# A change to a kernel

A Trainium2 kernel in Tile for eight cores. Each change is traced through the code before it is run; then its result is given, and at the end why.

## The inputs

From the reference program:

~~~python
kernel_name = 'mk_xattn_ffn_d1_seqx_r2_be86ed'
~~~

The reference program's inputs, by name, type and shape, before any split over the cores:

~~~text
x: bfloat16 [2, 2048, 512]
ctx_1024: bfloat16 [2, 77, 512]
mask_Bx1x1xS2_ff1: bfloat16 [2, 1, 1, 77]
L0_xattn_wq: bfloat16 [512, 512]
L0_xattn_bq: bfloat16 [512]
L0_xattn_wk: bfloat16 [512, 512]
L0_xattn_bk: bfloat16 [512]
L0_xattn_wv: bfloat16 [512, 512]
L0_xattn_bv: bfloat16 [512]
L0_xattn_wo: bfloat16 [512, 512]
L0_xattn_bo: bfloat16 [512]
L0_ffn_w_q: bfloat16 [512, 2048]
L0_ffn_bn_gamma: bfloat16 [2048]
L0_ffn_bn_beta: bfloat16 [2048]
L0_ffn_keys: bfloat16 [8, 128, 2, 128]
L0_ffn_down_embed: bfloat16 [16384, 512]
L0_ffn_up_embed: bfloat16 [16384, 512]
~~~

## The kernel

This version passes the check below. Parts that the changes do not touch are left out, as marked.

~~~python
import concourse.bass as bass
import concourse.tile as tile
from concourse import mybir
F32 = mybir.dt.float32
F32R = mybir.dt.float32r
BF = mybir.dt.bfloat16
U16 = mybir.dt.uint16
U32 = mybir.dt.uint32
ALU = mybir.AluOpType
ACT = mybir.ActivationFunctionType
AX = mybir.AxisListType
GROUPS = [list(range(8))]
# ... lines 13 to 18 left out
def kernel(tc, ins, outs):
    nc = tc.nc
    x_d = ins["x"][0]
    ctx_d = ins["ctx_1024"][0]
    mask_d = ins["mask_Bx1x1xS2_ff1"]
    wd_d, wu_d = ins["L0_ffn_down_embed"], ins["L0_ffn_up_embed"]
    out = outs[0]
    NT, H, S2 = 4, 16, 77
    ND = 320
    HSLOT = 22
    from contextlib import ExitStack
    with ExitStack() as st:
        cp = st.enter_context(tc.sbuf_pool(name="const", bufs=1))
        wk = st.enter_context(tc.sbuf_pool(name="work", bufs=2))
        ps = st.enter_context(tc.psum_pool(name="ps", bufs=1))
        big = st.enter_context(tc.sbuf_pool(name="big", bufs=1))
        class At:
            def __init__(self, start, end):
                self.o, self.end = start, end
            def tile(self, shape, dt, name, **kw):
                n = 1
                for v in shape[1:]:
                    n *= v
                n = -(-n * {BF: 2, U16: 2}.get(dt, 4) // 32) * 32
                t = big.tile(shape, dt, name=name, tag=name, offset=self.o)
                self.o += n
                assert self.o <= self.end, (name, self.o, self.end)
                return t
        GEND = 128 * ND * 2
        SOFF = GEND + HSLOT * 4 * ND * 2
        XOFF = SOFF + 3 * 4096
        HEND = XOFF
        ap = At(GEND, HEND)
        def over(shape, dt, name, offset):
            return big.tile(shape, dt, name=name, tag=name, offset=offset)
        QOFF, KOFF = 32768, 65536
        cnt = [0, 0]
        def psA(shape, dt=F32):
            cnt[0] += 1
            if cnt[0] % 5 < 3:
                return ps.tile(shape, dt, name="psA", tag="psA", bufs=3)
            return ps.tile(shape, dt, name="psG", tag="psG", bufs=2)
        def psB(shape, dt=F32):
            return ps.tile(shape, dt, name="psB", tag="psB", bufs=2)
        nc.scalar.preload_act_table_set("natural_log_exp_and_others")
        x_sb = over([128, NT, 512], BF, "x_sb", XOFF)
        xv = x_d.rearrange("(j p) d -> p j d", p=128)
        nc.sync.dma_start(out=x_sb[:, 0:2, :], in_=xv[:, 0:2, :])
        ctx_sb = ap.tile([S2, 512], BF, name="ctx_sb")
# ... lines 68 to 95 stand in the diff
            nc.sync.dma_start(out=wqb[:, k, :], in_=wq_v[:, k, :])
        keys_sb = ap.tile([128, 8, 256], BF, name="keys_sb")
        nc.sync.dma_start(out=keys_sb[:], in_=ins["L0_ffn_keys"].rearrange("h k p d -> k h (p d)"))
        ident = cp.tile([128, 128], BF, name="ident")
        nc.gpsimd.memset(ident[:], 1.0)
        nc.gpsimd.affine_select(out=ident[:], in_=ident[:], pattern=[[-1, 128]], compare_op=ALU.is_equal, fill=0.0, base=0, channel_multiplier=1)
        ones = cp.tile([128, 128], BF, name="ones")
        nc.vector.memset(ones[:], 1.0)
        epst = cp.tile([128, 1], F32, name="epst")
        nc.vector.memset(epst[:], 1e-5)
        iota8 = cp.tile([128, 8], F32, name="iota8")
        nc.gpsimd.iota(iota8[:], pattern=[[1, 8]], base=0, channel_multiplier=0, allow_small_or_imprecise_dtypes=True)
        nm = ap.tile([128, NT, 128], BF, name="nm")
        nc.gpsimd.memset(nm[:], 0.0)
        identf = cp.tile([128, 128], F32, name="identf")
        nc.gpsimd.tensor_copy(identf[:], ident[:])
        selc = ap.tile([128, 4], F32, name="selc")
        nc.vector.tensor_reduce(selc[:], ident[:].rearrange("p (q g) -> p g q", g=32)[:, 0:4, :], axis=AX.X, op=ALU.add)
        sel = ap.tile([128, 4, S2], BF, name="sel")
        nc.vector.tensor_copy(sel[:], selc[:].unsqueeze(2).to_broadcast([128, 4, S2]))
        def ln_stats(mv, j, xin):
            st6 = wk.tile([128, 6], F32, name="st6", bufs=4)
            nc.vector.bn_stats(st6[:], xin)
            nc.vector.bn_aggr(mv[:, j, :], st6[:])
# ... lines 120 to 129 stand in the diff
            for j in (2 * jj, 2 * jj + 1):
                xn = ap.tile([128, 512], BF, name="xn%d" % j)
                nc.vector.tensor_scalar(xn[:], x_sb[:, j, :], mv1[:, j, 0:1], rs1[:, j:j + 1], ALU.subtract, ALU.mult)
                pt = psB([128, 4, 128], BF)
# ... lines 134 to 222 stand in the diff
        for p in range(2):
            for hh in range(2):
                pt = psB([128, 4, 128], BF)
# ... lines 226 to 282 stand in the diff
            s1 = wk.tile([128, 8], F32, name="s1")
            s2 = wk.tile([128, 8], F32, name="s2")
            s3 = wk.tile([128, 8], F32, name="s3")
            mm = wk.tile([128, 8], F32, name="mm")
            yy = wk.tile([128, 8], F32, name="yy")
            iy = wk.tile([128, 8], U32, name="iy")
            nc.vector.tensor_reduce(s1[:], av[:, :, :, :, 1], axis=AX.XY, op=ALU.add)
            nc.vector.tensor_tensor(tm[:], av[:, :, :, :, 1], av[:, :, :, :, 1], ALU.mult)
            nc.vector.tensor_reduce(s3[:], av[:, :, :, :, 2], axis=AX.XY, op=ALU.add)
            nc.vector.tensor_reduce(s2[:], tm[:], axis=AX.XY, op=ALU.add)
            nc.vector.tensor_scalar(s1[:], s1[:], 1.0 / 16, None, ALU.mult)
            nc.vector.scalar_tensor_tensor(s2[:], s2[:], 256.0, s3[:], ALU.mult, ALU.add)
            nc.vector.tensor_tensor(mm[:], s1[:], s1[:], ALU.mult)
            nc.vector.scalar_tensor_tensor(s2[:], s2[:], 1.0 / 4096, mm[:], ALU.mult, ALU.subtract)
            nc.vector.tensor_scalar(s2[:], s2[:], 0.0, 1e-5, ALU.max, ALU.add)
            nc.vector.tensor_scalar(iy[:], s2[:].bitcast(U32), 1, None, ALU.logical_shift_right)
            nc.vector.tensor_scalar(yy[:].bitcast(U32), iy[:], -1.0, float(0x5F3759DF), ALU.mult, ALU.add)
            for _ in range(3):
                nc.vector.tensor_tensor(mm[:], yy[:], yy[:], ALU.mult)
                nc.vector.scalar_tensor_tensor(mm[:], mm[:], -0.5, s2[:], ALU.mult, ALU.mult)
                nc.vector.scalar_tensor_tensor(yy[:], mm[:], 1.5, yy[:], ALU.add, ALU.mult)
            for p in range(2):
                sl = slice(p * 8 + hh * 4, p * 8 + hh * 4 + 4)
                v4 = slice(p * 4, p * 4 + 4)
                nc.vector.tensor_tensor(bnA[:, sl], yy[:, v4], colT[:, sl], ALU.mult)
                nc.vector.tensor_tensor(bnB[:, sl], s1[:, v4], bnA[:, sl], ALU.mult)
                nc.vector.tensor_tensor(bnB[:, sl], colT[:, 16 + p * 8 + hh * 4:16 + p * 8 + hh * 4 + 4], bnB[:, sl], ALU.subtract)
        ks = over([128, 16, 128], F32R, "ks", KOFF + 8192)
        bcol = cp.tile([128, 16], F32R, name="bcol")
        brow2 = over([1, 16, 128], F32R, "brow2", 0)
        onesr = over([1, 128], F32R, "onesr", 8192)
        def norm(hh):
            nc.vector.tensor_copy(bcol[:, hh * 4:hh * 4 + 4], bnB[:, hh * 4:hh * 4 + 4])
            nc.vector.tensor_copy(bcol[:, 8 + hh * 4:8 + hh * 4 + 4], bnB[:, 8 + hh * 4:8 + hh * 4 + 4])
            for i, e in enumerate(halves[hh]):
                if i % 2:
                    nc.scalar.activation(ks[:, e, :], keysT[:, e, :], ACT.Identity, scale=bnA[:, e:e + 1])
                else:
                    nc.vector.tensor_scalar(ks[:, e, :], keysT[:, e, :], bnA[:, e:e + 1], None, ALU.mult)
        def bias_rows():
            nc.scalar.copy(onesr[:], ones[0:1, :])
            for p in range(2):
                for hh in range(2):
                    pq = ps.tile([1, 4, 128], F32, name="psA", tag="psA", bufs=3)
                    e0 = p * 8 + hh * 4
# ... lines 328 to 333 stand in the diff
            pq = ps.tile([128, 4, 128], F32, name="psA", tag="psA", bufs=3)
            e0 = p * 8 + hh * 4
            if j:
                nc.tensor.matmul(pq[:], onesr[:], brow2[:, e0:e0 + 4, :], start=True, stop=False)
            for h in range(4):
                e = e0 + h
                nc.tensor.matmul(pq[:, h, :], q2[:, e, j * 128:(j + 1) * 128], ks[:, e, :], start=not j, stop=False if not j else h == 3)
                if not j:
                    nc.tensor.matmul(pq[:, h, :], bcol[:, e:e + 1].to_broadcast([128, 128]), keysT[:, e, :], start=False, stop=True)
            return pq
        def maxes(pq, m8, i8, p):
            for h in range(4):
                nc.vector.max(m8[:, p, h, :], pq[:, h, :])
                nc.vector.max_index(i8[:, p, h, :], m8[:, p, h, :], pq[:, h, :])
                yield 0.4, 0
        def m8i8():
            return wk.tile([128, 2, 4, 8], F32, name="m8"), wk.tile([128, 2, 4, 8], U16, name="i8")
        def decode(j, hh, m8, i8):
            if8 = wk.tile([128, 2, 4, 8], F32, name="if8")
            nc.vector.tensor_copy(if8[:], i8[:])
            asc = wk.tile([128, 4, 8, 8], F32, name="asc")
            nc.vector.tensor_tensor(asc[:], m8[:, 0].unsqueeze(3).to_broadcast([128, 4, 8, 8]),
                                    m8[:, 1].unsqueeze(2).to_broadcast([128, 4, 8, 8]), ALU.add)
            s8 = wk.tile([128, 4, 8], F32, name="s8")
            p8 = wk.tile([128, 32], U16, name="p8")
# ... lines 359 to 364 left out
            pij = wk.tile([128, 2, 32], U16, name="pij")
            nc.vector.tensor_scalar(pij[:, 0, :], p8[:], 3, None, ALU.logical_shift_right)
            nc.vector.tensor_scalar(pij[:, 1, :], p8[:], 7, None, ALU.bitwise_and)
            pf = wk.tile([128, 2, 32], F32, name="pf")
            nc.vector.tensor_copy(pf[:], pij[:])
            eq = wk.tile([128, 64, 8], F32, name="eq")
            nc.vector.tensor_tensor(eq[:], pf[:].rearrange("p i s -> p (i s)").unsqueeze(2).to_broadcast([128, 64, 8]),
                                    iota8[:].unsqueeze(1).to_broadcast([128, 64, 8]), ALU.is_equal)
            yield 0.9, 0
            eqv = eq[:].rearrange("p (h s) k -> p h s k", s=8)
            nc.vector.tensor_tensor(eqv, eqv, if8[:].rearrange("p i h k -> p (i h) k").unsqueeze(2).to_broadcast([128, 8, 8, 8]), ALU.mult)
            dp = dups[j]
            nc.vector.tensor_reduce(dp[:, 0:2, hh * 32:hh * 32 + 32], eq[:].rearrange("p (i s) k -> p i s k", i=2), axis=AX.X, op=ALU.add)
            if j < 2:
                nc.vector.scalar_tensor_tensor(idx_all[:, j, hh * 32:hh * 32 + 32], dp[:, 0, hh * 32:hh * 32 + 32], 128.0, dp[:, 1, hh * 32:hh * 32 + 32], ALU.mult, ALU.add)
            yield 1.3, 0
            th = wk.tile([128, 4, 8], F32, name="th")
            t3 = wk.tile([128, 4, 8], F32, name="t3")
            nc.vector.tensor_tensor(th[:], s8[:], s8[:, :, 0:1].to_broadcast([128, 4, 8]), ALU.subtract)
            nc.scalar.activation(th[:], th[:], ACT.Tanh, scale=0.5)
            nc.vector.tensor_scalar(t3[:], th[:], -1.0, 1.0, ALU.mult, ALU.add)
            yield 0.2, 0
            nc.vector.reciprocal(t3[:], t3[:])
            nc.vector.scalar_tensor_tensor(th[:], th[:], 1.0, t3[:], ALU.add, ALU.mult)
            ssum = wk.tile([128, 4], F32, name="ssum")
# ... lines 390 to 397 stand in the diff
                pass
        for _ in decode(0, 0, m8, i8):
            pass
        gp = st.enter_context(tc.sbuf_pool(name="gath", bufs=4))
        oh = st.enter_context(tc.sbuf_pool(name="oneh", bufs=2))
        o_sb = over([128, NT, 512], BF, "o_sb", XOFF)
        identz = cp.tile([128, 128], BF, name="identz")
        nc.gpsimd.memset(identz[:], 0.0)
        nc.gpsimd.tensor_tensor(identz[:, 64:128], ident[:, 0:64], ident[:, 64:128], ALU.add)
        iotaM = cp.tile([128, 128, 8], BF, name="iotaM")
        nc.gpsimd.iota(iotaM[:], pattern=[[1, 128], [0, 8]], base=0, channel_multiplier=0, allow_small_or_imprecise_dtypes=True)
        idxr = cp.tile([128, 32], U32, name="idxr")
        gater = cp.tile([128, 32], F32, name="gater")
        G = over([128, 128, ND], BF, "G", 0)
        GS = 8
        NG = 12
        acc = {}
        def group(g):
            if g < 8:
                return g * GS, idx_all[:, 0, :], dups[0][:, 2, :], x2g[:, 0, :], ident, 0, g == 0, g == 7
            return (g - 8) * GS, idxr[:], gater[:], x2g[:, 1, :], identz, 1, g == 8, g == 11
        gds, gus, hvs, avs, dgs = {}, {}, {}, {}, {}
        def gather(n):
            g, k = n // 16, n % 16
            s0, idx = group(g)[:2]
            if k < 8:
                t = gp.tile([128, 512], BF, name="gd", bufs=5)
                src = wd_d
                gds[n] = t
            else:
                t = gp.tile([128, 512], BF, name="gu", bufs=8)
                src = wu_d
                gus[n] = t
            c = s0 + k % 8
            nc.gpsimd.indirect_dma_start(out=t[:], out_offset=None, in_=src[:, :], in_offset=bass.IndirectOffsetOnAxis(ap=idx[:, c:c + 1], axis=0))
        def dot(n):
            g, k = n // 16, n % 16
# ... lines 435 to 441 stand in the diff
            nc.scalar.activation(scr[:], scr[:], ACT.Identity, accum_out=hvs[g][:, k:k + 1])
        def act_g(g):
            avs[g] = wk.tile([128, GS], F32, name="av_")
            nc.scalar.activation(avs[g][:], hvs[g][:], ACT.Gelu_apprx_tanh)
        def av_g(g):
            s0, _, gates = group(g)[:3]
            nc.vector.tensor_tensor(avs[g][:], avs[g][:], gates[:, s0:s0 + GS], ALU.mult)
        def diag(g, k):
            dg = gp.tile([128, 128], BF, name="dg", bufs=4)
            nc.scalar.activation(dg[:], group(g)[4][:], ACT.Identity, scale=avs[g][:, k:k + 1])
            dgs[g, k] = dg
        def mm_up(g, k):
            _, _, _, _, _, a, first, last = group(g)
            if first and k == 0:
                acc[a] = ps.tile([128, 512], F32, name="acc", tag="acc", bufs=1)
            nc.tensor.matmul(acc[a][:], dgs.pop((g, k))[:], gus.pop(16 * g + 8 + k)[:], start=(first and k == 0), stop=(last and k == 7))
            if last and k == 7:
                r = slice(0, 128) if a == 0 else slice(64, 128)
                nc.vector.tensor_tensor(o_sb[r, a, :], acc[a][r, :], x1[r, a, :], ALU.add)
        def gate(j, nt, t0):
            dp = dups[j]
            nc.vector.tensor_copy(dp[:, :, 64:128], dp[:, :, 0:64])
            pt = ps.tile([128, 3, 128], F32, name="psG", tag="psG", bufs=2)
            for i in range(3):
                nc.tensor.transpose(pt[:, i, :], dp[:, i, :], identf[:])
            yield 0.3, 0.5
            S = oh.tile([128, 3, 64], BF, name="S")
            hn = nt // 2
            nc.vector.tensor_copy(S[0:64, :, :hn], pt[0:64, :, 0:hn])
            nc.vector.tensor_copy(S[64:128, :, :hn], pt[64:128, :, hn:nt])
            yield 0.5, 0
            prev = None
            for p0 in range(0, hn + 8, 8):
                if p0 < hn:
                    U = oh.tile([128, 128, 8], BF, name="U")
                    V = oh.tile([128, 128, 8], BF, name="V")
                    bc = [S[:, i, p0:p0 + 8].unsqueeze(1).to_broadcast([128, 128, 8]) for i in range(3)]
                    nc.vector.tensor_tensor(U[:], iotaM[:], bc[0], ALU.is_equal)
                    yield 0.6, 0
                    nc.vector.tensor_tensor(V[:], iotaM[:], bc[1], ALU.is_equal)
                    nc.vector.tensor_tensor(V[:], V[:], bc[2], ALU.mult)
                    yield 1.2, 0
                if prev is not None:
                    for q in range(2):
                        pgs = [ps.tile([128, 4, 128], F32, name="psG", tag="psG", bufs=2) for a in range(2)]
                        for p in range(4):
                            for a in range(2):
                                r = slice(64 * a, 64 * a + 64)
# ... lines 490 to 496 stand in the diff
            bn(1)
            norm(1)
            yield 3.5, 0
            units = [(0, 1)] + [(j, hh) for j in (1, 2, 3) for hh in range(2)]
            halfs = [(j, hh, p) for j, hh in units for p in range(2)]
            nxt = sims(*halfs[0])
            bias_rows()
            yield 0, 0.4
            for i, (j, hh, p) in enumerate(halfs):
                pq, nxt = nxt, (sims(*halfs[i + 1]) if i + 1 < len(halfs) else None)
                if p == 0:
                    m8, i8 = m8i8()
                yield 0, 0.4
                yield from maxes(pq, m8, i8, p)
                if p == 1:
                    yield from decode(j, hh, m8, i8)
                    if (j, hh) == (1, 1):
# ... lines 514 to 523 left out
        def stream(name):
            ns[0] += 1
            return over([128, 4, 512], BF, "%s%d" % (name, ns[0]), SOFF + 4096 * (ns[0] % 3))
        def hidden(i):
            c, r = chunks[i]
            dT = stream("dT")
            nc.sync.dma_start(out=dT[:].rearrange("p i e -> p (i e)"), in_=dT_all[c, r])
            h = over([128, 4, ND], BF, "H%d" % i, GEND + (i % HSLOT) * 4 * ND * 2)
            for il in range(4):
                ph = psB([128, ND])
                for k in range(4):
                    nc.tensor.matmul(ph[:], dT[:, il, k * 128:(k + 1) * 128], x2Tb[:, k, :], start=(k == 0), stop=(k == 3))
# ... lines 536 to 539 left out
        def upload(i):
            c, r = chunks[i]
            up = stream("up")
# ... lines 543 to 545 left out
        def gated(i):
            c, r = chunks[i]
            ix0 = r * 16 + c * 4
            nc.vector.tensor_tensor(Hc[i][:], Hc[i][:], G[:, ix0:ix0 + 4, :], ALU.mult)
        def pe_led():
# ... lines 551 to 554 left out
            accs.extend(ps.tile([128, ND], F32, name="psA", tag="psA", bufs=3) for m in range(3))
            accs.append(ps.tile([128, ND], F32, name="psG", tag="psG", bufs=2))
# ... lines 557 to 568 left out
        with tc.manual_schedule(engines={ENG.Pool}):
# ... lines 570 to 585 left out
                        if v is None or v == "end":
                            clock["p"] = max(clock["p"], t)
                        else:
                            clock["p"] += v
                        moved = True
                    if not moved:
                        return
            def at(n, fn, *a):
                events.setdefault(n, []).append((fn, a))
            for n in range(16 * NG):
                g, k = n // 16, n % 16
                if k < 8:
                    at(n + 3, dot, n)
                if k == 7:
                    at(n + 4, act_g, g)
                    at(n + 5, av_g, g)
                    for kk in range(8):
# ... lines 603 to 609 stand in the diff
                    fn(*a)
                    if fn is dot:
                        clock["d"] += 0.35
                    elif fn is mm_up:
                        clock["p"] += 0.25
                t = (n + 1) * 0.955
                clock["d"] = max(clock["d"], t - 2)
                clock["p"] = max(clock["p"], t - 2)
                fill(t)
            fill(1e9)
        oT = over([128, 4, ND], F32, "oT", 40960)
        every = over([128, NT, 8, 512], BF, "every", 0)
        for m in range(4):
            (nc.vector.tensor_copy if m % 2 else nc.scalar.copy)(oT[:, m, :], accs[m][:])
        def send(j):
            with tc.collective(replica_groups=GROUPS, shared_outs=[every[:, j]], sems=1) as cc:
                (recv,) = cc.sems
                cc.remote_dma_broadcast_einops(every[:, j], o_sb[:, j, :], remote_sem=recv, repeat="R p f -> S p R f")
                cc.wait_inc(recv, 16, acquire=[every[:, j]])
            for a in range(2):
                (nc.scalar if a else nc.sync).dma_start(out=out[a].rearrange("(r j p) d -> j p r d", j=NT, p=128)[j], in_=every[:, j, a * 4:a * 4 + 4, :])
        send(0)
        for j, t0, nt in ((1, 0, 64), (2, 64, 128), (3, 192, 128)):
            pt = psB([128, 4, 128])
            for m in range(4):
                nc.tensor.transpose(pt[:nt, m, :], oT[:, m, t0:t0 + nt], identf[:])
            nc.vector.tensor_tensor(o_sb[:nt, j, :], pt[:nt].rearrange("p m d -> p (m d)"), x1[:nt, j, :], ALU.add)
            send(j)
~~~

## The check

Each version is built for the chip and then run in the instruction-level simulator with its race detector on. The run must end, and the outputs must be finite and agree with the reference within bounds. A version can fail by a data race, a semaphore race, a deadlock, NaN or inf, wrong values, a read of memory that it has not written, or a refusal by the build. The simulator fills memory that was never written with NaN and refuses most reads of bytes that still belong to an earlier tile. Tile gives a tile its slot at its first write; tiles of one tag take their slots in the order in which the code first writes them, while other ready work may be reordered; a deadlock over slots is found when the kernel is built. The race detector takes semaphore waits and drains, with what follows from them, as order. Queue order serves between TensorE's matmuls and transposes, except in the row-tile case below; on another engine it does not order a compute instruction's write after an earlier compute instruction's read, whatever the distance. It also counts as data races, when nothing orders them, two engines on one PSUM bank and 32-partition quadrant, reads included; two matmuls from different row tiles of one tiling mode into one bank and quadrant; and two Pool instructions in which different Q7 cores both read or both write the same 16 partitions, the cores being counted from each operand's start partition. A wait on an engine's compute instruction covers its earlier compute instructions. Most reads of SBUF or PSUM bytes last written under another tensor's name are refused, padding included.

## Change 1, to the kernel above

~~~diff
--- before.py
+++ after.py
@@ -68,28 +68,34 @@
         nc.scalar.dma_start(out=ctx_sb[:], in_=ctx_d)
         nc.sync.dma_start(out=x_sb[:, 2:4, :], in_=xv[:, 2:4, :])
         dn_own = over([128, 16, 512], BF, "dn_own", KOFF)
-        dT_own = ap.tile([128, 16, 4, 128], BF, name="dT_own")
+        dT_own = over([128, 16, 4, 128], BF, "dT_own", SOFF - 16384)
         wqf = over([128, 4, 2048], F32R, "wqf", 0)
-        pid = nc.sync.partition_id()
-        nc.sync.dma_start(out=dn_own[:], in_=wd_d[bass.ds(pid * 2048, 2048), :].rearrange("(i p) d -> p i d", p=128))
         W = {}
         rzo = ap.o
-        for n, e in (("wk", nc.scalar), ("wq", nc.sync), ("wv", nc.sync), ("wo", nc.sync)):
+        for n in ("wk", "wq", "wv", "wo"):
             W[n] = ap.tile([128, 4, 512], BF, name=n)
+        def loadw(n, e):
             e.dma_start(out=W[n][:], in_=ins["L0_xattn_" + n].rearrange("(k p) e -> p k e", p=128))
+        loadw("wk", nc.scalar)
+        loadw("wq", nc.sync)
+        pid = nc.sync.partition_id()
+        for i in range(4):
+            nc.sync.dma_start(out=dn_own[:, 4 * i:4 * i + 4, :], in_=wd_d[bass.ds(pid * 2048 + 512 * i, 512), :].rearrange("(i p) d -> p i d", p=128))
+        loadw("wv", nc.sync)
+        loadw("wo", nc.sync)
         rows = ap.tile([40, 128], BF, name="rows")
         nc.gpsimd.dma_start(out=rows[32:36, :], in_=ins["L0_xattn_bq"].rearrange("(e p) -> e p", p=128))
         nc.gpsimd.dma_start(out=rows[36:40, :], in_=ins["L0_xattn_bk"].rearrange("(e p) -> e p", p=128))
         nc.gpsimd.dma_start(out=rows[0:16, :], in_=ins["L0_ffn_bn_gamma"].rearrange("(e p) -> e p", p=128))
         nc.gpsimd.dma_start(out=rows[16:32, :], in_=ins["L0_ffn_bn_beta"].rearrange("(e p) -> e p", p=128))
         brow = ap.tile([1, 2, 512], BF, name="brow")
-        nc.scalar.dma_start(out=brow[:, 0, :], in_=ins["L0_xattn_bv"][None, :])
-        nc.scalar.dma_start(out=brow[:, 1, :], in_=ins["L0_xattn_bo"][None, :])
         mrep = ap.tile([128, S2], BF, name="mrep")
         nc.scalar.dma_start(out=mrep[:], in_=mask_d[0, 0, 0, :].partition_broadcast(128))
         mcol = ap.tile([S2, 1], BF, name="mcol")
         with nc.allow_non_contiguous_dma("mask column"):
             nc.scalar.dma_start(out=mcol[:], in_=mask_d[0, 0, 0, :].unsqueeze(1))
+        nc.scalar.dma_start(out=brow[:, 0, :], in_=ins["L0_xattn_bv"][None, :])
+        nc.scalar.dma_start(out=brow[:, 1, :], in_=ins["L0_xattn_bo"][None, :])
         wqb = over([128, 4, 2048], BF, "wqb", QOFF)
         wq_v = ins["L0_ffn_w_q"].rearrange("(k p) e -> p k e", p=128)
         for k in range(4):
@@ -120,10 +126,23 @@
         def ln_rstd(rs, mv):
             nc.scalar.activation(rs, mv, ACT.Ln, bias=epst[:])
             nc.scalar.activation(rs, rs, ACT.Exp, scale=-0.5)
+        def psX(hf, shape, dt=F32):
+            if hf:
+                return ps.tile(shape, dt, name="psG", tag="psG", bufs=2)
+            return ps.tile(shape, dt, name="psA", tag="psA", bufs=3)
+        SC = 32.0 ** -0.5
+        colT = cp.tile([128, 40], F32, name="colT")
         mv1 = ap.tile([128, NT, 2], F32, name="mv1")
         rs1 = ap.tile([128, NT], F32, name="rs1")
         xnT = ap.tile([128, 4, 512], BF, name="xnT")
-        for jj in range(2):
+        qT = ap.tile([128, 4, 512], BF, name="qT")
+        mb = ap.tile([128, S2], BF, name="mb")
+        mcb = ap.tile([S2, 1], BF, name="mcb")
+        mcf = ap.tile([S2, 1], F32, name="mcf")
+        ctxT = ap.tile([128, 4, S2], BF, name="ctxT")
+        kT = ap.tile([128, 4, S2], BF, name="kT")
+        v_sb = ap.tile([S2, 512], BF, name="v_sb")
+        def ln1(jj):
             for j in (2 * jj, 2 * jj + 1):
                 ln_stats(mv1, j, x_sb[:, j, :])
             ln_rstd(rs1[:, 2 * jj:2 * jj + 2], mv1[:, 2 * jj:2 * jj + 2, 1])
@@ -134,89 +153,139 @@
                 for k in range(4):
                     nc.tensor.transpose(pt[:, k, :], xn[:, k * 128:(k + 1) * 128], ident[:])
                 (nc.vector.tensor_copy if j % 2 else nc.scalar.copy)(xnT[:, :, j * 128:(j + 1) * 128], pt[:])
-        colT = cp.tile([128, 40], F32, name="colT")
+        def qhalf(hf):
+            cs = slice(256 * hf, 256 * hf + 256)
+            for mm in range(2):
+                pq = psX(hf, [128, 2, 256])
+                for m in range(2):
+                    for k in range(4):
+                        nc.tensor.matmul(pq[:, m, :], W["wq"][:, k, (2 * mm + m) * 128:(2 * mm + m + 1) * 128], xnT[:, k, cs], start=(k == 0), stop=(k == 3))
+                for m in range(2):
+                    c = 32 + 2 * mm + m
+                    if m:
+                        nc.scalar.activation(qT[:, 2 * mm + m, cs], pq[:, m, :], ACT.Identity, scale=SC, bias=colT[:, c:c + 1])
+                    else:
+                        nc.vector.tensor_scalar(qT[:, 2 * mm + m, cs], pq[:, m, :], SC, colT[:, c:c + 1], ALU.mult, ALU.add)
+        ln1(0)
         pg = psB([128, 40], BF)
         nc.tensor.transpose(pg[:], rows[:], ident[:40, :40])
         nc.vector.tensor_copy(colT[:], pg[:])
-        SC = 32.0 ** -0.5
         nc.vector.tensor_scalar(colT[:, 32:36], colT[:, 32:36], SC, None, ALU.mult)
-        mb = ap.tile([128, S2], BF, name="mb")
         nc.vector.tensor_scalar(mb[:], mrep[:], 1.0, 1.0e9, ALU.subtract, ALU.mult)
-        mcb = ap.tile([S2, 1], BF, name="mcb")
-        nc.vector.tensor_scalar(mcb[:], mcol[:], 1.0, 1.0e9, ALU.subtract, ALU.mult)
-        mcf = ap.tile([S2, 1], F32, name="mcf")
-        nc.vector.tensor_copy(mcf[:], mcb[:])
-        ctxT = ap.tile([128, 4, S2], BF, name="ctxT")
         pt = psB([128, 4, S2 + 1], BF)
         for k in range(4):
             nc.tensor.transpose(pt[:, k, :S2], ctx_sb[:, k * 128:(k + 1) * 128], ident[:S2, :S2])
         nc.vector.tensor_copy(ctxT[:], pt[:, :, :S2])
-        kT = ap.tile([128, 4, S2], BF, name="kT")
+        pk = psB([128, 4, S2])
         for m in range(4):
-            pk = psB([128, S2])
             for k in range(4):
-                nc.tensor.matmul(pk[:], W["wk"][:, k, m * 128:(m + 1) * 128], ctxT[:, k, :], start=(k == 0), stop=(k == 3))
-            nc.vector.tensor_scalar(kT[:, m, :], pk[:], colT[:, 36 + m:37 + m], None, ALU.add)
-        dT_all = nc.dram_tensor("dT_all", [4, 8, 128, 2048], BF)
-        for i in range(0, 16, 2):
-            pt = psB([128, 2, 4, 128], BF)
-            for ii in range(2):
+                nc.tensor.matmul(pk[:, m, :], W["wk"][:, k, m * 128:(m + 1) * 128], ctxT[:, k, :], start=(k == 0), stop=(k == 3))
+        for m in range(4):
+            nc.vector.tensor_scalar(kT[:, m, :], pk[:, m, :], colT[:, 36 + m:37 + m], None, ALU.add)
+        qhalf(0)
+        ln1(1)
+        nc.vector.tensor_scalar(mcb[:], mcol[:], 1.0, 1.0e9, ALU.subtract, ALU.mult)
+        nc.vector.tensor_copy(mcf[:], mcb[:])
+        nmT = ap.tile([128, 512], BF, name="nmT")
+        def rowmax(hf):
+            for j in (2 * hf, 2 * hf + 1):
+                for q in range(4):
+                    pq = psX(hf, [128, 4, S2])
+                    r = slice(32 * q, 32 * q + 32)
+                    nc.tensor.matmul(pq[:], ones[32 * q:32 * q + 1, :], mb[32 * q:32 * q + 1, :].unsqueeze(1).to_broadcast([1, 4, S2]), start=True, stop=False)
+                    for g in range(4):
+                        nc.tensor.matmul(pq[:, g, :], qT[r, g, j * 128:(j + 1) * 128], kT[r, g, :], start=False, stop=(g == 3))
+                    nc.vector.tensor_reduce(nm[:, j, 32 * q:32 * q + 4], pq[:], axis=AX.X, op=ALU.max, negate=True)
+                pt = psB([128, 128], BF)
+                nc.tensor.transpose(pt[:], nm[:, j, :], ident[:])
+                nc.scalar.copy(nmT[:, j * 128:(j + 1) * 128], pt[:])
+        aT = over([S2, 2, 4, 4, 256], BF, "aT", QOFF + 16384)
+        cT = ap.tile([128, 4, 512], BF, name="cT")
+        def exps(hf):
+            cs = slice(256 * hf, 256 * hf + 256)
+            for gp_ in range(2):
+                for q in range(4):
+                    r = slice(32 * q, 32 * q + 32)
+                    pq = psX(hf, [S2, 2, 256])
+                    for g in range(2):
+                        nc.tensor.matmul(pq[:, g, :], kT[r, 2 * gp_ + g, :], qT[r, 2 * gp_ + g, cs], start=True, stop=False)
+                        nc.tensor.matmul(pq[:, g, :], sel[r, 2 * gp_ + g, :], nmT[r, cs], start=False, stop=True)
+                    nc.scalar.activation(aT[:, hf, q, 2 * gp_:2 * gp_ + 2, :], pq[:], ACT.Exp, bias=mcf[:])
+        def context(hf):
+            cs = slice(256 * hf, 256 * hf + 256)
+            for gp_ in range(2):
+                pc, pz = psB([128, 2, 256]), psB([128, 2, 256])
+                for q in range(4):
+                    nc.tensor.matmul(pz[32 * q:32 * q + 32, :, :], ones[:S2, :32], aT[:, hf, q, 2 * gp_:2 * gp_ + 2, :], start=True, stop=True)
+                for q in range(4):
+                    for g in range(2):
+                        h = 4 * (2 * gp_ + g) + q
+                        nc.tensor.matmul(pc[32 * q:32 * q + 32, g, :], v_sb[:, h * 32:h * 32 + 32], aT[:, hf, q, 2 * gp_ + g, :], start=True, stop=True)
+                rz = over([128, 2, 256], F32, "rz%d%d" % (hf, gp_), rzo + 2048 * (2 * hf + gp_))
+                nc.scalar.activation(rz[:], pz[:], ACT.Ln)
+                nc.scalar.activation(rz[:], rz[:], ACT.Exp, scale=-1.0)
+                nc.vector.tensor_tensor(cT[:, 2 * gp_:2 * gp_ + 2, cs], pc[:], rz[:], ALU.mult)
+        x1 = cp.tile([128, NT, 512], BF, name="x1")
+        x2g = cp.tile([128, 2, 512], BF, name="x2g")
+        x2T = over([128, 4, 512], F32R, "x2T", KOFF + 8192)
+        x2Tb = cp.tile([128, 4, ND], BF, name="x2Tb")
+        mv2 = cp.tile([128, NT, 2], F32, name="mv2")
+        rs2 = cp.tile([128, NT], F32, name="rs2")
+        def x2half(hf):
+            pos = {}
+            for j in (2 * hf, 2 * hf + 1):
+                po = psX(hf, [128, 512])
+                pos[j] = po
+                nc.tensor.matmul(po[:], ident[:], x_sb[:, j, :], start=True, stop=False)
+                nc.tensor.matmul(po[:], ones[0:1, :], brow[:, 1, :], start=False, stop=False)
                 for k in range(4):
-                    nc.tensor.transpose(pt[:, ii, k, :], dn_own[:, i + ii, k * 128:(k + 1) * 128], ident[:])
-            (nc.vector.tensor_copy if i % 4 else nc.scalar.copy)(dT_own[:, i:i + 2, :, :], pt[:])
-        for c in range(4):
-            with tc.collective(replica_groups=GROUPS, shared_outs=[dT_all[c]], sems=1, stream="dT") as cc:
-                (recv,) = cc.sems
-                cc.remote_dma_broadcast_einops(dT_all[c], dT_own[:, 4 * c:4 * c + 4, :, :].rearrange("p i k e -> p (i k e)"), remote_sem=recv, repeat="R p f -> S R p f")
-                cc.wait_inc(recv, 16, acquire=[dT_all[c]])
-        qT = ap.tile([128, 4, 512], BF, name="qT")
-        for m in range(4):
-            pq = psA([128, 512])
-            for k in range(4):
-                nc.tensor.matmul(pq[:], W["wq"][:, k, m * 128:(m + 1) * 128], xnT[:, k, :], start=(k == 0), stop=(k == 3))
-            nc.scalar.activation(qT[:, m, :], pq[:], ACT.Identity, scale=SC, bias=colT[:, 32 + m:33 + m])
-        nmT = ap.tile([128, 512], BF, name="nmT")
-        for j in range(NT):
-            for q in range(4):
-                pq = psA([128, 4, S2])
-                r = slice(32 * q, 32 * q + 32)
-                nc.tensor.matmul(pq[:], ones[32 * q:32 * q + 1, :], mb[32 * q:32 * q + 1, :].unsqueeze(1).to_broadcast([1, 4, S2]), start=True, stop=False)
-                for g in range(4):
-                    nc.tensor.matmul(pq[:, g, :], qT[r, g, j * 128:(j + 1) * 128], kT[r, g, :], start=False, stop=(g == 3))
-                nc.vector.tensor_reduce(nm[:, j, 32 * q:32 * q + 4], pq[:], axis=AX.X, op=ALU.max, negate=True)
-            pt = psB([128, 128], BF)
-            nc.tensor.transpose(pt[:], nm[:, j, :], ident[:])
-            nc.scalar.copy(nmT[:, j * 128:(j + 1) * 128], pt[:])
-        v_sb = ap.tile([S2, 512], BF, name="v_sb")
+                    nc.tensor.matmul(po[:], cT[:, k, j * 128:(j + 1) * 128], W["wo"][:, k, :], start=False, stop=(k == 3))
+                ln_stats(mv2, j, po[:])
+                ln_rstd(rs2[:, j:j + 1], mv2[:, j, 1:2])
+                x2f = ap.tile([128, 512], F32, name="x2f%d" % j)
+                nc.vector.tensor_scalar(x2f[:], po[:], mv2[:, j, 0:1], rs2[:, j:j + 1], ALU.subtract, ALU.mult)
+                pt = psX(hf, [128, 4, 128])
+                for k in range(4):
+                    nc.tensor.transpose(pt[:, k, :], x2f[:, k * 128:(k + 1) * 128], identf[:])
+                (nc.vector.tensor_copy if j % 2 else nc.scalar.copy)(x2T[:, :, j * 128:(j + 1) * 128], pt[:])
+                nc.scalar.copy(x1[:, j, :], po[:])
+                if j == 0:
+                    nc.scalar.copy(x2g[:, 0, :], x2f[:])
+                if j == 1:
+                    nc.scalar.copy(x2g[64:128, 1, :], x2f[64:128, :])
+                    nc.sync.dma_start(out=x2g[0:64, 1, :], in_=x2g[64:128, 1, :])
+            if hf:
+                nc.vector.tensor_copy(x2Tb[:, :, 64:320], x2T[:, :, 256:512])
+            else:
+                nc.vector.tensor_copy(x2Tb[:, :, 0:64], x2T[:, :, 128:192])
+        rowmax(0)
         pv = psB([S2, 512])
         for k in range(4):
             nc.tensor.matmul(pv[:], ctxT[:, k, :], W["wv"][:, k, :], start=(k == 0), stop=False)
         nc.tensor.matmul(pv[:], ones[0:1, :S2], brow[:, 0, :], start=False, stop=True)
         nc.scalar.copy(v_sb[:], pv[:])
-        aT = over([S2, H, 512], BF, "aT", QOFF + 16384)
-        cT = ap.tile([128, 4, 512], BF, name="cT")
-        for g in range(4):
-            pss = [psA([S2, 512]) for q in range(4)]
-            for q in range(4):
-                r = slice(32 * q, 32 * q + 32)
-                nc.tensor.matmul(pss[q][:], kT[r, g, :], qT[r, g, :], start=True, stop=False)
-            for q in range(4):
-                r = slice(32 * q, 32 * q + 32)
-                nc.tensor.matmul(pss[q][:], sel[r, g, :], nmT[r, :], start=False, stop=True)
-            for q in range(4):
-                nc.scalar.activation(aT[:, 4 * g + q, :], pss[q][:], ACT.Exp, bias=mcf[:])
-        for g in range(4):
-            pc, pz = psB([128, 512]), psB([128, 512])
-            for q in range(4):
-                h = 4 * g + q
-                nc.tensor.matmul(pz[32 * q:32 * q + 32, :], ones[:S2, :32], aT[:, h, :], start=True, stop=True)
-            for q in range(4):
-                h = 4 * g + q
-                nc.tensor.matmul(pc[32 * q:32 * q + 32, :], v_sb[:, h * 32:h * 32 + 32], aT[:, h, :], start=True, stop=True)
-            rz = big.tile([128, 512], F32, name="rz%d" % g, tag="rz%d" % g, offset=rzo + 2048 * g)
-            nc.scalar.activation(rz[:], pz[:], ACT.Ln)
-            nc.scalar.activation(rz[:], rz[:], ACT.Exp, scale=-1.0)
-            nc.vector.tensor_tensor(cT[:, g, :], pc[:], rz[:], ALU.mult)
+        qhalf(1)
+        dT_all = nc.dram_tensor("dT_all", [4, 8, 128, 2048], BF)
+        for i in range(0, 16, 2):
+            pt = ps.tile([128, 2, 4, 128], BF, name="acc", tag="acc", bufs=1)
+            for ii in range(2):
+                for k in range(4):
+                    nc.tensor.transpose(pt[:, ii, k, :], dn_own[:, i + ii, k * 128:(k + 1) * 128], ident[:])
+            (nc.vector.tensor_copy if i % 4 else nc.scalar.copy)(dT_own[:, i:i + 2, :, :], pt[:])
+        def send_dT(cc, sem, i, n):
+            c, f = i // 4, (i % 4) * 512
+            cc.remote_dma_broadcast_einops(dT_all[c][:, :, f:f + 512 * n], dT_own[:, i:i + n, :, :].rearrange("p i k e -> p (i k e)"), remote_sem=sem, repeat="R p f -> S R p f")
+            return lambda: cc.wait_inc(sem, 16, acquire=[dT_all[c][:, :, f:f + 512 * n]])
+        with tc.collective(replica_groups=GROUPS, shared_outs=[dT_all[0], dT_all[1]], sems=4, stream="dT") as cc:
+            for w in [send_dT(cc, cc.sems[i], 2 * i, 2) for i in range(4)]:
+                w()
+        exps(0)
+        rowmax(1)
+        context(0)
+        exps(1)
+        x2half(0)
+        context(1)
+        x2half(1)
         for k in range(4):
             nc.gpsimd.tensor_copy(wqf[:, k, :], wqb[:, k, :])
         keysT = over([128, 16, 128], F32R, "keysT", KOFF)
@@ -226,57 +295,11 @@
                 for h in range(4):
                     nc.tensor.transpose(pt[:, h, :], keys_sb[:, hh * 4 + h, p * 128:(p + 1) * 128], ident[:])
                 nc.vector.tensor_copy(keysT[:, p * 8 + hh * 4:p * 8 + hh * 4 + 4, :], pt[:])
-        x1 = cp.tile([128, NT, 512], BF, name="x1")
-        x2g = cp.tile([128, 2, 512], BF, name="x2g")
-        x2T = over([128, 4, 512], F32R, "x2T", KOFF + 8192)
-        x2Tb = cp.tile([128, 4, ND], BF, name="x2Tb")
-        mv2 = cp.tile([128, NT, 2], F32, name="mv2")
-        rs2 = cp.tile([128, NT], F32, name="rs2")
-        pos = []
-        for j in range(NT):
-            po = psA([128, 512])
-            pos.append(po)
-            nc.tensor.matmul(po[:], ident[:], x_sb[:, j, :], start=True, stop=False)
-            nc.tensor.matmul(po[:], ones[0:1, :], brow[:, 1, :], start=False, stop=False)
-            for k in range(4):
-                nc.tensor.matmul(po[:], cT[:, k, j * 128:(j + 1) * 128], W["wo"][:, k, :], start=False, stop=(k == 3))
-            ln_stats(mv2, j, po[:])
-        for jj in range(2):
-            ln_rstd(rs2[:, 2 * jj:2 * jj + 2], mv2[:, 2 * jj:2 * jj + 2, 1])
-            for j in (2 * jj, 2 * jj + 1):
-                x2f = big.tile([128, 512], F32, name="x2f%d" % j, tag="x2f%d" % j, offset=rzo + 2048 * j)
-                nc.vector.tensor_scalar(x2f[:], pos[j][:], mv2[:, j, 0:1], rs2[:, j:j + 1], ALU.subtract, ALU.mult)
-                nc.scalar.copy(x1[:, j, :], pos[j][:])
-                pt = psB([128, 4, 128])
-                for k in range(4):
-                    nc.tensor.transpose(pt[:, k, :], x2f[:, k * 128:(k + 1) * 128], identf[:])
-                (nc.vector.tensor_copy if j % 2 else nc.scalar.copy)(x2T[:, :, j * 128:(j + 1) * 128], pt[:])
-                if j == 0:
-                    nc.scalar.copy(x2g[:, 0, :], x2f[:])
-                if j == 1:
-                    nc.scalar.copy(x2g[64:128, 1, :], x2f[64:128, :])
-                    nc.sync.dma_start(out=x2g[0:64, 1, :], in_=x2g[64:128, 1, :])
-        nc.vector.tensor_copy(x2Tb[:, :, 0:64], x2T[:, :, 128:192])
-        nc.vector.tensor_copy(x2Tb[:, :, 64:320], x2T[:, :, 256:512])
         q2 = big.tile([128, 16, 512], F32R, name="q2", tag="q2", offset=QOFF)
         bnA = cp.tile([128, 16], F32, name="bnA")
         bnB = cp.tile([128, 16], F32, name="bnB")
         halves = [list(range(4)) + list(range(8, 12)), list(range(4, 8)) + list(range(12, 16))]
         allsts = []
-        for hh in range(2):
-            stats = cp.tile([128, 8, 6], F32, name="stats%d" % hh)
-            allst = over([128, 8, 48], F32, "allst%d" % hh, XOFF + 1536 * hh)
-            for i, e in enumerate(halves[hh]):
-                pq = psA([128, 512])
-                for k in range(4):
-                    nc.tensor.matmul(pq[:], wqf[:, k, e * 128:(e + 1) * 128], x2T[:, k, :], start=(k == 0), stop=(k == 3))
-                nc.vector.bn_stats(stats[:, i, :], pq[:])
-                nc.scalar.copy(q2[:, e, :], pq[:])
-            with tc.collective(replica_groups=GROUPS, shared_outs=[allst[:]], sems=1) as cc:
-                (recv,) = cc.sems
-                cc.remote_dma_broadcast_einops(allst[:], stats[:].rearrange("p e s -> p (e s)"), remote_sem=recv, repeat="R p f -> S p R f")
-                cc.wait_inc(recv, 16, acquire=[allst[:]])
-            allsts.append(allst)
         def bn(hh):
             av = allsts[hh][:].rearrange("p r (e o s) -> p e r o s", o=2, s=3)
             tm = wk.tile([128, 8, 8, 2], F32, name="tm", bufs=1)
@@ -328,6 +351,23 @@
                     for h in range(4):
                         nc.tensor.matmul(pq[:, h, :], bcol[:, e0 + h:e0 + h + 1], keysT[:, e0 + h, :], start=True, stop=True)
                     nc.scalar.copy(brow2[:, e0:e0 + 4, :], pq[:])
+        for hh in range(2):
+            stats = cp.tile([128, 8, 6], F32, name="stats%d" % hh)
+            allst = over([128, 8, 48], F32, "allst%d" % hh, XOFF + 1536 * hh)
+            allsts.append(allst)
+            for i, e in enumerate(halves[hh]):
+                pq = psA([128, 512])
+                for k in range(4):
+                    nc.tensor.matmul(pq[:], wqf[:, k, e * 128:(e + 1) * 128], x2T[:, k, :], start=(k == 0), stop=(k == 3))
+                nc.vector.bn_stats(stats[:, i, :], pq[:])
+                nc.scalar.copy(q2[:, e, :], pq[:])
+                if hh and i == 3:
+                    bn(0)
+            with tc.collective(replica_groups=GROUPS, shared_outs=[allst[:]], sems=1) as cc:
+                (recv,) = cc.sems
+                cc.remote_dma_broadcast_einops(allst[:], stats[:].rearrange("p e s -> p (e s)"), remote_sem=recv, repeat="R p f -> S p R f")
+                cc.wait_inc(recv, 16, acquire=[allst[:]])
+        norm(0)
         idx_all = cp.tile([128, 2, 64], U32, name="idx_all")
         dups = [cp.tile([128, 3, 128], F32, name="dup%d" % j) for j in range(NT)]
         def sims(j, hh, p):
@@ -390,8 +430,6 @@
             nc.vector.tensor_reduce(ssum[:], th[:], axis=AX.X, op=ALU.add)
             nc.vector.reciprocal(ssum[:], ssum[:])
             nc.vector.tensor_tensor(dp[:, 2, hh * 32:hh * 32 + 32].rearrange("p (h k) -> p h k", k=8), th[:], ssum[:].unsqueeze(2).to_broadcast([128, 4, 8]), ALU.mult)
-        bn(0)
-        norm(0)
         m8, i8 = m8i8()
         for p in range(2):
             for _ in maxes(sims(0, 0, p), m8, i8, p):
@@ -435,7 +473,7 @@
             if k == 0:
                 hvs[g] = wk.tile([128, GS], F32, name="hv")
             scr = gp.tile([128, 512], BF, name="scr", bufs=3)
-            if g == 11:
+            if k % 2:
                 nc.vector.tensor_tensor_reduce(scr[:], gds.pop(n)[:], group(g)[3], 1.0, 0.0, ALU.mult, ALU.add, hvs[g][:, k:k + 1])
                 return
             nc.vector.tensor_tensor(scr[:], gds.pop(n)[:], group(g)[3], ALU.mult)
@@ -490,7 +528,7 @@
                                 nc.tensor.matmul(pgs[a][:, p, :], prev[1][r, :, 4 * q + p], prev[0][r, :, 4 * q + p], start=True, stop=True)
                         for a in range(2):
                             t = t0 + a * hn + p0 - 8 + 4 * q
-                            (nc.vector.tensor_copy if a + q == 0 else nc.scalar.copy)(G[:, :, t:t + 4].rearrange("p x t -> p t x"), pgs[a][:])
+                            nc.scalar.copy(G[:, :, t:t + 4].rearrange("p x t -> p t x"), pgs[a][:])
                         yield 0, 0.8
                 prev = (U, V)
         def dve_led():
@@ -603,7 +641,15 @@
                         at(n + 6 + kk, diag, g, kk)
                         at(n + 7 + kk, mm_up, g, kk)
             fill(0.0)
+            late = []
+            ccs = ExitStack()
+            cc = ccs.enter_context(tc.collective(replica_groups=GROUPS, shared_outs=[dT_all[2], dT_all[3]], sems=8, stream="dT"))
             for n in range(16 * NG + 16):
+                if n in (1, 3, 5, 7, 12, 17, 22, 27):
+                    late.append(send_dT(cc, cc.sems[len(late)], 8 + len(late), 1))
+                    late[-1]()
+                    if len(late) == 8:
+                        ccs.close()
                 if n < 16 * NG:
                     gather(n)
                 for fn, a in events.get(n, ()):
~~~

### Trace

1. Hunks in order.
- Loads: `dT_own` moves from `ap.tile` to `over(..., SOFF - 16384)`. The weight loads are reordered, `dn_own` arrives in four DMAs, and the `brow` DMAs move later.
- Prologue: `psX` picks tag psG (2 bufs) or psA (3 bufs). `qT`, `mb`, `mcb`, `mcf`, `ctxT`, `kT`, `v_sb` are created earlier, and `ln1` and `qhalf` become functions.
- Attention: split in halves (`rowmax`, `exps`, `context`, `x2half`). `aT` is reshaped, and `x2f` becomes an `ap.tile` instead of lying at `rzo`. The `dT_own` transposes use the tag "acc". One collective with 4 semaphores sends chunks 0 and 1.
- Stats loop: moved below `bn`/`norm`, with `bn(0)` called inside the second half.
- Decode: `bn(0)` and `norm(0)` are removed from their old place.
- `dot`: `tensor_tensor_reduce` for odd k. `G` evacuation: always `nc.scalar.copy`.
- Gather loop: a collective with 8 semaphores sends `dT_own` items 8 to 15 at n = 1, 3, 5, 7, 12, 17, 22, 27.

2. The four `dn_own` DMAs: rows `pid * 2048 + 512 * i`, count 512, rearranged by p=128 to i=4, landing in `dn_own[:, 4i:4i+4, :]`. For i=3 this is rows 1536 to 2047 into items 12 to 15. The content is as before. All `brow` reads (`pv`, `po`) come after its DMAs in the code, so this closes.

3. `dT_own` placement, in bytes. GEND = 128·320·2 = 81920. SOFF = 81920 + 22·4·320·2 = 138240. XOFF = 138240 + 12288 = 150528, which is also HEND. `dT_own` is 16·4·128·2 = 16384 bytes, so it covers 121856 to 138240. In offsets from GEND this is 39936 to 56320.

Does the `ap` region stay below 39936? Running sum of `ap` tiles:
- ctx_sb 1024, four W 16384: 17408.
- rows 256, brow 2048, mrep 160, mcol 32: 19904.
- keys_sb 4096, nm 1024, selc 32, sel 640: 25696.
- mv1 32, rs1 32, xnT 4096, qT 4096: 33952.
- mb 160, mcb 32, mcf 32, ctxT 640, kT 640, v_sb 1024: 36480.
- xn0 to xn3: 36480 to 40576.
- nmT: 40576 to 41600. cT: 41600 to 45696.
- x2f0 45696, x2f1 47744, x2f2 49792, x2f3 51840, ending at 53888.

The assert in `At.tile` only compares with HEND (offset 68608), so it does not stop this. Yet xn3, nmT, cT and all four x2f lie wholly or partly inside `dT_own`.

4. Are those lifetimes disjoint from that of `dT_own`? It is first written by `(nc.vector.tensor_copy if i % 4 else nc.scalar.copy)(dT_own[:, i:i + 2, :, :], pt[:])`, after `qhalf(1)`. Its last read is `send_dT(cc, cc.sems[len(late)], 8 + len(late), 1)` at n = 27, inside the gather loop. Between these the code runs `exps`, `rowmax(1)`, `context` and `x2half`, which write nmT, cT and x2f0 to x2f3.

By bytes, items 8 to 15 are offsets 48128 to 56320. x2f1 (47744 to 49792), x2f2 and x2f3 fall on items 8 to 13, which the late sends still have to read. So even a byte-wise view gives no disjoint lifetimes in code order.

5. Can the wait be satisfied? An overlapping tile must wait until the earlier one is released, and release follows the last accessor. Take code order first. x2f3's first write, `nc.vector.tensor_scalar(x2f[:], po[:], ...)`, needs `dT_own` released, hence the send at n = 27. That send is in the Pool manual schedule, behind `gather(0)` and later gathers. `gather(0)` reads `idx_all`, which comes from `decode(0, 0, ...)`, from `sims`, from `q2`, from x2T, and x2T comes from the transposes of `x2f`. The chain closes on itself.

6. Could reordering rescue it by placing `dT_own` after the others? At its first copy nmT is already live from `rowmax(0)`, so that copy waits for the reads in `exps(1)`. Other ready work may pass, so cT, written in `context(0)`, can take its bytes first, and `dT_own` then also waits for cT's last reads in `x2half(1)`.

x2T adds another link: x2T is at KOFF + 8192 = 73728, inside `dn_own` (65536 to 81920). So x2T cannot be written until every transpose of `dn_own` is done. Those go through tag "acc" with bufs=1, so the second pair waits for the first copy into `dT_own`. x2T therefore needs `dT_own` to have been placed and, but for its last pair, filled.

7. The remaining escape is that all of x2f0 to x2f3 get written and released while x2T waits, and `dT_own` is placed after them. In `x2half(1)` tag psG has two slots, taken in the order po2, pt2, po3, pt3. po3 can use po2's slot; pt3 would need pt2's, or po3's once po3 is read.

The last read of cT is the k = 3 matmul of po3. At that moment x2f2 has been read into pt2, or is about to be. x2f3 still waits for `ln_stats` and `ln_rstd` on po3, while the copy into `dT_own` stands earlier in the code and its pt is ready. `dT_own` is thus likely placed first, and x2f3 (51840 to 53888, inside 39936 to 56320) is then stuck behind the late sends, as in step 5. The escape needs a very particular schedule; the printed code does not ask for it.

8. Remaining places, briefly.
- `exps`: both matmuls of one bank use the same row slice r. The g = 1 `start=True` clears the bank's bits only after the g = 0 pair has finished accumulating, and the Trainium skill's PSUM page says bits are cleared, not data. Closed.
- `context`: column tiles q write separate quadrants, each with `start=True` and no later accumulation. Closed.
- rz at rzo + 2048·(2hf + gp_) covers rzo to rzo + 8192, the bytes of wk and wq. wq's last use is `qhalf(1)`, before `context(0)`. `W["wo"]` at rzo + 12288 is clear. Closed.
- `bn(0)` at hh = 1, i = 3 uses `allsts[0]`, filled by the first collective. `allsts.append(allst)` now precedes the loop. Closed.
- Late semaphores: eight sends, indices 0 to 7, one each, waiting for 16. `ccs.close()` follows the eighth, and items 8 to 15 map to chunks 2 and 3 with f = 0, 512, 1024, 1536. Closed.
- `tensor_tensor_reduce` writes column k of `hvs[g]`, which is created at k = 0. Closed.

9. Weighing: the overlap of `dT_own` with nmT, cT and x2f is fixed by arithmetic, and its lifetime now reaches into the gather loop, which depends on x2f. The expected failure is a cycle of slot waits, found when the kernel is built. Should the allocator let the tiles overlap instead, the late sends would read bytes now owned by x2f, a stale-tile read; that is the second possibility. No other place examined shows a fault that would be met earlier.

Verdict before the run: it deadlocks (chance of passing: 8 in 100).

### Result

The version deadlocked.

~~~text
concourse.bass_interp.DeadlockException: Deadlock detected!
Tile allst0_827 (needed by I-885, InstRemoteDMABroadcastHostgenTriggerAnt from kernel.py::366) is waiting for a slot of tag 'allst0' (without tag= or offset=, a tile's tag is its name) of pool 'big' (bufs=1); live tiles on the bytes of that tag's free slots: x_sb_107.
Tile onesr_825 (needed by I-1315, InstTensorCopy from kernel.py::346) is waiting for a slot of tag 'onesr' (without tag= or offset=, a tile's tag is its name) of pool 'big' (bufs=1); live tiles on the bytes of that tag's free slots: wqf_114.
Tile psB_712 (needed by I-713, InstMatmult from kernel.py::219) is waiting for a slot of tag 'psB' (without tag= or offset=, a tile's tag is its name) of pool 'ps' (bufs=2); all of that tag's slots are held by psB_581, psB_599.
Tile cT_282 (needed by I-598, InstTensorTensor from kernel.py::227) is waiting for a slot of tag 'cT' (without tag= or offset=, a tile's tag is its name) of pool 'big' (bufs=1); live tiles on the bytes of that tag's free slots: dT_own_113.
Tile dT4_1168 (needed by I-1169, InstDMACopy from kernel.py::568) is waiting for a slot of tag 'dT4' (without tag= or offset=, a tile's tag is its name) of pool 'big' (bufs=1); live tiles on the bytes of that tag's free slots: dT1_1087.
Tile dT5_1244 (needed by I-1245, InstDMACopy from kernel.py::568) is waiting for a slot of tag 'dT5' (without tag= or offset=, a tile's tag is its name) of pool 'big' (bufs=1); live tiles on the bytes of that tag's free slots: dT2_1114.
Tile dT6_1291 (needed by I-1292, InstDMACopy from kernel.py::568) is waiting for a slot of tag 'dT6' (without tag= or offset=, a tile's tag is its name) of pool 'big' (bufs=1); live tiles on the bytes of that tag's free slots: dT3_1141.
If the tiles on a line above must be live at the same time, raise bufs= for their tag or give some of them another tag.
[cut]
~~~

## Trying a fix

Steps 3 to 5 found it. In the message `cT_282` (I-598) waits on the bytes of `dT_own_113`, and `psB_712` waits behind `psB_581` and `psB_599`. nmT, cT and x2f0 to x2f3 need bytes outside 121856 to 138240; SOFF to XOFF is free until the streams.

~~~diff
--- before.py
+++ after.py
@@ -143,4 +143,5 @@
         kT = ap.tile([128, 4, S2], BF, name="kT")
         v_sb = ap.tile([S2, 512], BF, name="v_sb")
+        nmT = ap.tile([128, 512], BF, name="nmT")
         def ln1(jj):
             for j in (2 * jj, 2 * jj + 1):
@@ -187,5 +188,4 @@
         nc.vector.tensor_scalar(mcb[:], mcol[:], 1.0, 1.0e9, ALU.subtract, ALU.mult)
         nc.vector.tensor_copy(mcf[:], mcb[:])
-        nmT = ap.tile([128, 512], BF, name="nmT")
         def rowmax(hf):
             for j in (2 * hf, 2 * hf + 1):
@@ -201,5 +201,5 @@
                 nc.scalar.copy(nmT[:, j * 128:(j + 1) * 128], pt[:])
         aT = over([S2, 2, 4, 4, 256], BF, "aT", QOFF + 16384)
-        cT = ap.tile([128, 4, 512], BF, name="cT")
+        cT = over([128, 4, 512], BF, "cT", SOFF + 8192)
         def exps(hf):
             cs = slice(256 * hf, 256 * hf + 256)
@@ -243,5 +243,5 @@
                 ln_stats(mv2, j, po[:])
                 ln_rstd(rs2[:, j:j + 1], mv2[:, j, 1:2])
-                x2f = ap.tile([128, 512], F32, name="x2f%d" % j)
+                x2f = over([128, 512], F32, "x2f%d" % j, SOFF + 2048 * j)
                 nc.vector.tensor_scalar(x2f[:], po[:], mv2[:, j, 0:1], rs2[:, j:j + 1], ALU.subtract, ALU.mult)
                 pt = psX(hf, [128, 4, 128])
~~~

nmT moves to offsets 36480 to 37504 from GEND, below 39936. The xn tiles end at 41600; only xn2 and xn3 touch `dT_own`, and both are read before its first write. x2f takes 8192 bytes and cT 4096, exactly the 12288 up to XOFF, and the streams follow them in program order. The remaining risk is H15 onwards against the late sends, in partly left-out code, or a race the deadlock hid. Chance of passing: 80 in 100.

The patched version passed the check.

The run confirms that moving `nmT`, `cT` and `x2f` ends the deadlock, and the check found no race or wrong value; the patched version was not run on a chip. No run tested the moves singly, so the need for `nmT`'s is not proven, though the text before the patch says that `nmT` needs other bytes. It is first written before `dT_own`, and in the printed code its last reads, in `exps(1)`, do not need `dT_own`. The late sends stay. Given up: streams over `SOFF` to `XOFF` wait for the last reads of `cT` and `x2f`. The assert in `At.tile` still compares with `HEND` and would miss the same slip.

## Why change 1 failed

The deciding rule comes from the message: a tile gets no slot while a live tile holds its bytes. Tiles placed by offset on shared bytes keep their first writes in program order, each waiting for the last use of the earlier tiles on its bytes. Outside loops, branches and blocks, a hand-set offset is therefore safe from this deadlock where the earlier tile's last use does not depend on the later one. Here `cT` waits for the late sends of `dT_own`; these stand behind `gather(0)` in the Pool order, and `gather(0)` needs `idx_all`, which is computed from `cT` through `x2f` and `x2T`. Before the change `dT_own` had its own `ap` bytes, and every send of it preceded attention.

On a chip. The build stops while the instructions are being ordered, so no program exists and nothing reaches a chip.

The trace in hindsight. Steps 3 to 5 decided it, and their byte sum and the cycle through the late sends and `gather(0)` hold.

The blocked tile differs from the one followed. Step 6 allowed that "cT, written in `context(0)`, can take its bytes first", and step 7 went on to `x2f3`. That allowance is false: both tiles are placed by offset on shared bytes, so `dT_own`, whose first write stands earlier in the code, goes first whatever other work is ready. In the run `cT` waited, so the cycle closed before `x2f3` was reached.

Step 7's escape is false for the same reason, as is its statement that `dT_own` is only "likely placed first": no schedule may write `x2f0` to `x2f3` before `dT_own` on the shared bytes. How `nmT` stood is not shown. Step 9's second possibility, a stale-tile read, was not reached. In the patched version `nmT`, `cT` and `x2f` no longer overlap `dT_own`; of the tiles moved or shifted, only `xn2` and `xn3` do, and their last reads precede its first write in the code.

To carry over. When a buffer is moved to a hand-set offset and its last read is moved later, add up in bytes every tile that can fall on it. Check that none of those first written after it feeds the work that must precede that last read, and that the last use of those first written before it does not depend on the buffer.
